# A change to a kernel

A Trainium2 kernel in raw Bass. Each change is traced through the code before it is run; then its result is given, and at the end why.

## The inputs

From the reference program:

~~~python
kernel_name = 'mk_gnn_resnorm_d4_gnn_r64_4a9d79'
~~~

The reference program's inputs, by name, type and shape:

~~~text
x: float32 [100000, 160]
src: int32 [25000]
dst: int32 [25000]
edge_attr_16: float32 [25000, 16]
edge_attr_4: float32 [25000, 4]
edge_attr_8: float32 [25000, 8]
node_vec1: float32 [100000, 1]
L0_gnn_gamma_s: float32 [64]
L0_gnn_beta_s: float32 [64]
L0_gnn_gamma_v: float32 [32]
L0_gnn_Ws_src: float32 [64, 64]
L0_gnn_Wv_src: float32 [32, 32]
L0_gnn_Ws_dst: float32 [64, 64]
L0_gnn_Wv_dst: float32 [32, 32]
L0_gnn_W_rbf: float32 [16, 224]
L0_gnn_W_alpha: float32 [96, 64]
L0_gnn_alpha_dot: float32 [1, 4, 16]
L0_gnn_Ws_val: float32 [96, 64]
L0_gnn_Wv_val: float32 [128, 32]
L0_gnn_Wg: float32 [64, 32]
L0_gnn_w2_ss: float32 [64]
L0_gnn_w2_sv: float32 [64]
L0_gnn_w2_vs: float32 [32]
L0_gnn_w2_vv0: float32 [32]
L0_gnn_w2_vv1: float32 [32]
L0_gnn_Ws_vlin: float32 [96, 64]
L0_gnn_Wv_vlin: float32 [128, 32]
L0_gnn_Wps: float32 [64, 64]
L0_gnn_Wpv: float32 [32, 32]
L1_gnn_Wsc0: float32 [64, 64]
L1_gnn_Wsc1: float32 [32, 32]
L1_gnn_Wl1_0: float32 [64, 64]
L1_gnn_Wl1_1: float32 [32, 32]
L1_gnn_Wfc1: float32 [8, 64]
L1_gnn_Wfc2: float32 [64, 64]
L1_gnn_Wfc3: float32 [64, 192]
L1_gnn_Wl2_s: float32 [96, 64]
L1_gnn_Wl2_v: float32 [96, 32]
L1_gnn_Wa: float32 [96, 1]
L2_gnn_Wfc1: float32 [16, 64]
L2_gnn_Wfc2: float32 [64, 192]
L2_gnn_Wsc0: float32 [64, 64]
L2_gnn_Wsc1: float32 [32, 32]
L2_gnn_Wl1_0: float32 [64, 64]
L2_gnn_Wl1_1: float32 [32, 32]
L2_gnn_Wl2_s: float32 [96, 64]
L2_gnn_Wl2_v: float32 [96, 32]
L2_gnn_Wa: float32 [96, 1]
L3_gnn_W_ss: float32 [64, 64]
L3_gnn_W_sv: float32 [64, 32]
L3_gnn_W_vs: float32 [32, 32]
L3_gnn_W_vv: float32 [32, 64]
L3_gnn_W_rad: float32 [160, 16]
L3_gnn_b_rad: float32 [160]
L3_gnn_L_s: float32 [64, 64]
L3_gnn_L_v: float32 [32, 32]
~~~

## The kernel

This version passes the check below. Parts that the changes do not touch are left out, as marked.

~~~python
from contextlib import ExitStack, contextmanager
import numpy as np
import concourse.bass as bass
from concourse import mybir
F32 = mybir.dt.float32
I32 = mybir.dt.int32
ALU = mybir.AluOpType
ACT = mybir.ActivationFunctionType
AX = mybir.AxisListType
P = 128
CS, CV = 64, 32
C = CS + 3 * CV
EPS = 1e-5
PAIR = 2
PLACES, NODE_PLACES = 4, 8
BODY = PLACES * PAIR
NEG = -1.0e30
ROW = C + 3
HR = 5
MW = 11
M_YA, M_Y, M_DST = 0, 4, 10
W96 = CS + CV
XN = 2 * C + 2 * CV
def cm(ap):
    return ap.rearrange("p (u c) -> p c u", c=3)
@contextmanager
def phase(nc):
    with nc.cleanup_on_exit():
        with ExitStack() as ctx:
            yield ctx
class Alloc:
    def __init__(self, nc, ctx, name, places=2):
        self.nc, self.ctx, self.name, self.places = nc, ctx, name, places
    def sb(self, name, shape, dt=F32):
        return self.ctx.enter_context(self.nc.sbuf_tensor(f"{self.name}_{name}", shape, dt))
    def ps(self, name, shape):
        return self.ctx.enter_context(self.nc.psum_tensor(f"{self.name}_{name}", shape, F32))
    def sem(self, name):
        return self.nc.alloc_semaphore(name=f"{self.name}_{name}")
    def sems(self, name, n=None):
        return [self.sem(f"{name}{b}") for b in range(n or self.places)]
    def sbs(self, name, shape, dt=F32):
        return [self.sb(f"{name}{b}", shape, dt) for b in range(self.places)]
def free(eng, sem, value):
    if not (isinstance(value, int) and value == 0):
        eng.wait_ge(sem, value)
def staged(eng, iters, front, tail, mid, last_tail=None):
    front(0)
    mid(0)
    front(1)
    tail(0)
    mid(1)
    with eng.Fori(2, iters) as i:
        front(i)
        tail(i - 1)
        mid(i)
    (last_tail or tail)(iters - 1)
def staged_late(eng, iters, front, tail, mid):
    front(0)
    mid(0)
    front(1)
    mid(1)
    tail(0)
    with eng.Fori(2, iters) as i:
        front(i)
# ... lines 66 to 71 stand in the diff
    eng.wait_ge(sem, value).then_inc(passed, 1)
def vec(ap):
    return ap.rearrange("p (c u) -> p c u", c=3)
class Tally:
    def __init__(self, sem, per):
        self.sem, self.per, self.n, self.i = sem, per, 0, 0
    def step(self, i):
        self.n, self.i = 0, i
    def done(self):
        assert self.n == self.per
    def add(self, ins, by):
        ins.then_inc(self.sem, by)
        self.n += by
    def wait(self, eng, passed):
        apart(eng, self.sem, self.i * self.per + self.n, passed)
def order_edges(nc, d):
    NT, E_pad, N = d["NT"], d["E_pad"], d["xa"].shape[0]
    given = {n: d["given_" + n] for n in ("eint", "ends", "dst_row", "src", "y", "attr16", "attr8")}
    CHUNKS = PLACES * PAIR
    CH = E_pad // CHUNKS
    LOADS, OPS = 5, 4 + 2 * CHUNKS + 2
    MOVES, BACK = 16 * (LOADS + 5), 16 * 14
    with phase(nc) as ctx:
        A = Alloc(nc, ctx, "order")
        ends, gt, worst = A.sb("ends", [P, NT, 2], I32), A.sb("gt", [P, NT]), A.sb("worst", [P, 1])
        row, worst1, flag = A.sb("row", [1, P]), A.sb("worst1", [1, 1]), A.sb("flag", [1, 1], I32)
        keys, lower = A.sb("keys", [P, E_pad], I32), A.sb("lower", [P, CH])
        own, key, ahead, mixed = (A.sb(n, [P, P], I32) for n in ("own", "key", "ahead", "mixed"))
        tri, all_ones = A.sb("tri", [P, P]), A.sb("all_ones", [P, P])
        dst, dst2, rank = (A.sb(n, [P, 1], I32) for n in ("dst", "dst2", "rank"))
        part, rankf = A.sb("part", [P, CHUNKS]), A.sb("rankf", [P, 1])
        ri, ra, ry = A.sb("ri", [P, 2], I32), A.sb("ra", [P, 24]), A.sb("ry", [P, 4])
        nx, real, d0 = (A.sb(n, [P, 1], I32) for n in ("nx", "real", "d0"))
        copied, ends_in, compared, worst_out, flag_set, passed = (
            A.sem(n) for n in ("copied", "ends_in", "compared", "worst_out", "flag_set", "passed"))
        prepared, keys_set, tri_set, ranked_moves, ranked_ops, back_moves, back_ops = (
            A.sem(n) for n in ("prepared", "keys_set", "tri_set", "ranked_moves", "ranked_ops", "back_moves", "back_ops"))
        sorted_i, sorted_a, sorted_y = (
            nc.dram_tensor(n, s, t, kind="Internal").ap() for n, s, t in (
                ("sorted_i", (E_pad + 1, 2), I32), ("sorted_a", (E_pad, 24), F32), ("sorted_y", (E_pad, 4), F32)))
        with nc.Block() as block:
            @block.sync
            def _(sp):
                sp.dma_start(ends[:, :, :], given["ends"]).then_inc(ends_in, 16)
                for n in given:
                    to, from_ = d[n], given[n]
                    if n in ("eint", "y"):
                        to, from_ = (t.rearrange("p k c -> p (k c)") for t in (to, from_))
                    sp.dma_start(to, from_).then_inc(copied, 16)
                sp.wait_ge(compared, 2)
                sp.dma_start(row[0:1, :], worst[:, 0:1], allow_slow_non_contiguous=True).then_inc(worst_out, 16)
                sp.wait_ge(copied, 16 * len(given))
            @block.vector
            def _(dve):
                dve.wait_ge(ends_in, 16)
                dve.tensor_tensor(gt[:, :], ends[:, :, 0], ends[:, :, 1], ALU.is_gt).then_inc(compared, 1)
                dve.wait_ge(compared, 1)
# ... lines 129 to 135 left out
                with dve.If(unordered != 0):
# ... lines 137 to 141 left out
                    with dve.Fori(0, NT) as t:
                        ops.step(t)
                        apart(dve, ranked_moves, t * MOVES + 16 * LOADS, passed)
                        ops.add(dve.tensor_scalar(key[:, :], own[:, :], 2.0, 1.0, ALU.mult, ALU.add), 1)
                        ops.add(dve.tensor_scalar(ahead[:, :], own[:, :], 2.0, None, ALU.mult), 1)
# ... lines 147 to 169 left out
            def _(pool):
                pool.wait_ge(flag_set, 1)
                unordered = pool.value_load(flag[0:1, 0:1], min_val=0, max_val=1)
                with pool.If(unordered != 0):
# ... lines 174 to 184 left out
                    with pool.Fori(0, NT) as t:
                        moves.step(t)
                        at = t * P
                        moves.add(pool.dma_start(own[:, :], given["dst_row"][0:1, bass.ds(at + 1, P)].partition_broadcast(P)), 16)
# ... lines 189 to 228 left out
def load_weights(nc, ctx, d):
# ... lines 230 to 361 left out
    half = tile("half", [P, PLACES, 2 * PAIR])
    big = [w[n] for n in w if n.endswith("_m") or n.endswith("_r")]
    with phase(nc) as pctx:
# ... lines 365 to 368 left out
        share, averages = A.sb("share", [P, P]), [A.ps(f"averages{k}", [P, 512]) for k in range(2)]
        zeroed, ident_done, weights_in = A.sem("zeroed"), A.sem("ident_done"), A.sem("weights_in")
        scaled, products, slots_set, averaged = A.sem("scaled"), A.sem("products"), A.sem("slots_set"), A.sem("averaged")
        slots_out = A.sem("slots_out")
        with nc.Block() as block:
            @block.gpsimd
            def _(pool):
                for t in big:
                    last = pool.memset(t[tuple(slice(None) for _ in t.shape)], 0.0)
                last.then_inc(zeroed, 1)
# ... lines 379 to 400 left out
            def _(dve):
                dve.memset(slots[:, :], d["E_pad"] + 1).then_inc(slots_set, 1)
                dve.memset(half[:, :, :], -0.5)
                dve.memset(share[:, :], 1.0 / CS)
# ... lines 405 to 423 left out
            def _(pe):
# ... lines 425 to 429 left out
                for k, t in enumerate((w["src_m"], dst_m)):
                    block_ = slice(CS * k, CS * k + CS)
                    ins = pe.matmul(averages[k][:, 0:CS], share[block_, :], t[block_, 0:CS], start=True, stop=True)
# ... lines 433 to 438 left out
def last_edges(dve, out, ends, flag, big, done, value):
    dve.tensor_tensor(flag, ends[:, :, 0], ends[:, :, 1], ALU.not_equal).then_inc(done, 1)
    dve.wait_ge(done, value + 1)
    dve.scalar_tensor_tensor(flag, ends[:, :, 0], float(-big), flag, ALU.add, ALU.mult).then_inc(done, 1)
    dve.wait_ge(done, value + 2)
    return dve.tensor_scalar(out, flag, float(big), None, ALU.add)
def centred_weights(nc, ctx, d, w):
# ... lines 446 to 452 left out
    with phase(nc) as pctx:
        B = Alloc(nc, pctx, "cws", 1)
        last = [B.sb(f"last{l}", [CV, C]) for l in sets]
# ... lines 456 to 458 left out
        mirrored, node_placed = B.sem("mirrored"), B.sem("node_placed")
        share = B.sb("share", [P, P])
        sums, means = (B.sb(n, [P, 2, len(sets)]) for n in ("sums", "means"))
        cols = [B.ps(f"cols{l}", [P, C]) for l in sets]
        loaded, zeroed, scaled, averaged, columns, ready_, placed = (
            B.sem(n) for n in ("loaded", "zeroed", "scaled", "averaged", "columns", "ready", "placed"))
        parts = [(t, P, 0, l) for l, t in enumerate(head)] + [(t, CV, 1, l) for l, t in enumerate(last)]
        with nc.Block() as block:
            @block.sync
            def _(sp):
                for l in sets:
                    if names[l]:
                        sp.dma_start(head[l][:, :], d[names[l]][0:P, :]).then_inc(loaded, 16)
                        sp.dma_start(last[l][:, :], d[names[l]][P:C, :]).then_inc(loaded, 16)
# ... lines 473 to 476 left out
                for l in sets:
                    sp.dma_start(tail[l][0:P - CV, :], head[l][CV:P, :]).then_inc(placed, 16)
                    sp.dma_start(tail[l][P - CV:P, :], last[l][:, :]).then_inc(placed, 16)
                    sp.dma_start(mid[l][CV:2 * CV, 0:C], last[l][:, :]).then_inc(placed, 16)
                    sp.dma_start(mid[l][2 * CV + 1:3 * CV + 1, C:2 * C], head[l][0:CV, :]).then_inc(placed, 16)
                sp.wait_ge(mirrored, 1)
                for l, (even, most, rest) in enumerate(((first_last, first_m, first_last_m),
                                                        (last[SECOND], second_m, second_last_m),
# ... lines 485 to 503 left out
            def _(dve):
# ... lines 505 to 510 left out
                dve.memset(share[:, :], 1.0 / C)
                dve.memset(head[ALONE][:, :], 0.0)
                dve.memset(last[ALONE][:, :], 0.0)
                dve.wait_ge(loaded, 16 * 8)
                scaled_sets = [(head[l], last[l]) for l in sets if names[l]] + [(first_head, first_last)]
# ... lines 516 to 520 left out
                for l in (THIRD, ALONE):
                    dve.tensor_tensor(head[l][:, 0:P], head[l][:, 0:P], w["ident"][:, :], ALU.add)
                    ins = dve.tensor_tensor(last[l][:, P:C], last[l][:, P:C], w["ident"][0:CV, 0:CV], ALU.add)
# ... lines 524 to 545 left out
                mirror(second_last_m, last[SECOND])
                apart_again(third_head, head[THIRD])
                apart_again(third_last, last[THIRD]).then_inc(mirrored, 1)
# ... lines 549 to 552 left out
                for k, l in enumerate((ALONE, 0)):
                    planes(both_head[:, k, :], head[l])
                    planes(both_tail[:, k, :], tail[l])
                    for g in range(PAIR):
# ... lines 557 to 559 left out
            def _(pe):
                pe.wait_ge(averaged, 1)
                for l in sets:
                    pe.matmul(cols[l][:, :], share[:, :], head[l][:, :], start=True, stop=False)
                    ins = pe.matmul(cols[l][:, :], share[0:CV, :], last[l][:, :], start=False, stop=True)
# ... lines 565 to 567 left out
def node_chain(nc, w, cw, d):
    N, NT = d["xa"].shape[0], d["NT"]
    G, NB, L, SLOTS, AHEAD = PAIR, NODE_PLACES, 3, 4, 2
# ... lines 571 to 573 left out
    iters = -(-N // step_rows)
# ... lines 575 to 579 left out
    with phase(nc) as ctx:
# ... lines 581 to 593 left out
        src, last = A.sb("src", [P, NT, 1], I32), A.sb("last", [P, NT], I32)
# ... lines 595 to 597 left out
        x_in, turned, turned_out, y_done, pre_done = (A.sems(n) for n in ("x_in", "turned", "turned_out", "y_done", "pre_done"))
        stats, u4_out, squares, out_ready, stored = (A.sems(n) for n in ("stats", "u4_out", "squares", "out_ready", "stored"))
# ... lines 600 to 603 left out
        start, passed, constants = A.sem("start"), A.sem("passed"), A.sem("constants")
        ends_in, ids_done, ring_in, ring_used = (A.sem(n) for n in ("ends_in", "ids_done", "ring_in", "ring_used"))
        src_in, last_set, last_out, asked_in, found_in, found_out = (
            A.sem(n) for n in ("src_in", "last_set", "last_out", "asked_in", "found_in", "found_out"))
        def half(h):
            return range(HALF * h, HALF * h + HALF)
        with nc.Block() as block:
            @block.sync
            def _(sp):
# ... lines 613 to 615 left out
                def load(i, b, row):
                    free(sp, centred[b], i)
                    sp.dma_start(xin[b][:, :, :], d["xp"][bass.ds(row + b * G * P, G * P), :]
                                 .rearrange("(p g) c -> p g c", g=G)).then_inc(x_in[b], 16)
                def attr_load(i, b, row):
                    free(sp, pre_done[b], 2 * i)
                    sp.dma_start(attr[b][:, :], d["attr"][bass.ds(row + b * G * P, G * P), :]
                                 .rearrange("(p g) c -> p (g c)", g=G)).then_inc(attr_in[b], 16)
                def out(i, b, row):
                    ready(sp, out_ready, i, b)
                    sp.dma_start(d["out"][bass.ds(row + b * G * P, G * P), :]
                                 .rearrange("(p g) c -> p g c", g=G), res[b][:, :, :]).then_inc(stored[b], 16)
# ... lines 628 to 643 left out
                sp.dma_start(d["LAST"], last[:, :]).then_inc(last_out, 16)
# ... lines 645 to 654 left out
                for b in range(NB):
                    sp.wait_ge(stored[b], 16 * (iters - 1))
                outs(iters - 1, last_row)
                for b in range(NB):
                    sp.wait_ge(stored[b], 16 * iters)
                sp.wait_ge(last_out, 16)
            @block.gpsimd
            def _(pool):
                top = pool.to_reg(N - 1)
                def factors(i, h):
# ... lines 665 to 671 left out
                    for b in half(h):
# ... lines 673 to 684 left out
                    for b in half(h):
# ... lines 686 to 693 left out
                    for b in half(h):
                        free(pool, out_ready[b], i)
                    apart(pool, kept[h], n, passed)
                    pool.tensor_tensor(rs[:, bs, :], safe[:, bs, :], w["half"][:, 0:HALF, 0:G], ALU.pow).then_inc(rs_ready[h], 1)
                def results(i):
                    for b in half(1):
                        free(pool, stored[b], 16 * i)
# ... lines 701 to 728 left out
                def sources_of(t, value):
                    pool.dma_start(asked[:, :], src[:, bass.ds(FIND * t, FIND), 0]).then_inc(asked_in, 16)
                    tail_(value)
# ... lines 732 to 747 left out
            def _(dve):
# ... lines 749 to 761 left out
                dve.tensor_copy(last[:, :], ids[:, :, 0]).then_inc(last_set, 1)
                def enter(i, b):
                    dve.wait_ge(x_in[b], 16 * i + 16)
# ... lines 765 to 769 left out
                def means(i, h):
                    bs = slice(HALF * h, HALF * h + HALF)
                    for b in half(h):
# ... lines 773 to 775 left out
                    for b in half(h):
# ... lines 777 to 779 left out
                def centre(i, b):
                    dve.wait_ge(meant[b // HALF], i + 1)
                    free(dve, pre_done[b], 0 if isinstance(i, int) and i == 0 else 2 * i - 1)
# ... lines 783 to 789 left out
                def advance(i, l, b):
# ... lines 791 to 794 left out
                    if not (isinstance(i, int) and i == 0):
# ... lines 796 to 799 left out
                    ins.then_inc(pre_done[b], 1)
                def statistics(i, l, b):
                    dve.wait_ge(pre_done[b], 2 * i + l)
# ... lines 803 to 807 left out
                def body(i, more=True):
                    first = isinstance(i, int) and i == 0
# ... lines 810 to 824 left out
                    if more:
                        means(i + 1, 0)
                        for b in half(0):
                            centre(i + 1, b)
                        for b in half(1):
                            enter(i + 1, b)
                        means(i + 1, 1)
                        for b in half(1):
                            centre(i + 1, b)
                    for b in half(0):
# ... lines 835 to 837 left out
                for h in range(2):
                    means(0, h)
                    for b in half(h):
# ... lines 841 to 845 left out
                for b in half(1):
                    statistics(iters - 1, 2, b)
            @block.scalar
            def _(act):
# ... lines 850 to 861 left out
                def result(i, b, k):
                    act.wait_ge(rs_ready[0], i + 1)
                    free(act, stored[b], 16 * i)
# ... lines 865 to 895 left out
                for b in half(0):
# ... lines 897 to 899 left out
            def _(pe):
                cut = slice(P - CV, 2 * P - CV)
                span = G * (C + 1) - 1
                def turn(i, l, b):
# ... lines 904 to 906 left out
                    else:
                        pe.wait_ge(pre_done[b], 2 * i + l)
# ... lines 909 to 916 left out
                def product(i, l, b):
                    s = b % SLOTS
                    pe.wait_ge(turned_out[b], L * i + l + 1)
                    if b >= SLOTS and l < 2:
                        pe.wait_ge(pre_done[b - SLOTS], 2 * i + l + 1)
                    elif b >= SLOTS:
                        pe.wait_ge(u4_out[b - SLOTS], i + 1)
                    elif l:
                        pe.wait_ge(pre_done[b + SLOTS], 2 * i + l)
# ... lines 926 to 951 left out
def source_chain(nc, w, cw, d):
    N, NT = d["xa"].shape[0], d["NT"]
    G, NB, L, SLOTS, AHEAD = PAIR, PLACES, 2, 2, 2
    STEPS = L * NB
    iters = NT // BODY
    assert iters % 2 and iters > 3
    with phase(nc) as ctx:
# ... lines 959 to 970 left out
        e_in, x_in, entered = ([A.sems(f"{n}{p}_") for p in range(2)] for n in ("e_in", "x_in", "entered"))
        meta_set = A.sems("meta_set")
        turned, turned_out, y_done, pre_done, z1_out, stats, out_ready, stored = (
            A.sems(n) for n in ("turned", "turned_out", "y_done", "pre_done", "z1_out", "stats", "out_ready", "stored"))
        parted, folded, varied, added, roots, inverse = (
            A.sem(n) for n in ("parted", "folded", "varied", "added", "roots", "inverse"))
        start, passed = A.sem("start"), A.sem("passed")
        def at(i, b):
            return (NB * i + b) * G
        def rounds(eng, body):
            body(0, 0)
            body(1, 1)
            with eng.Fori(2, iters - 1, 2) as i:
# ... lines 984 to 986 left out
        def landed(eng, sems, i, p, b, n):
            apart(eng, sems[p][b], n // 2 * (i - p) + n, passed)
        def since(i, n):
            return isinstance(i, int) and i < n
        with nc.Block() as block:
            @block.sync
            def _(sp):
# ... lines 994 to 1011 left out
                def stores(i):
                    for b in range(NB):
                        apart(sp, out_ready[b], i + 1, passed)
                        for l in range(3):
                            sp.dma_start(lanes(d[f"B{l + 1}"], at(i, b), G), xl[l][b][:, :, :]).then_inc(stored[b], 16)
# ... lines 1017 to 1036 left out
                for b in range(NB):
                    landed(sp, entered, iters - 1, 0, b, 32)
                    landed(sp, entered, iters - 2, 1, b, 32)
                    sp.wait_ge(stored[b], 48 * iters)
            @block.gpsimd
            def _(pool):
                top = pool.to_reg(N - 1)
                def gathers(i, p):
                    for b in range(NB):
                        if not since(i, 2):
                            landed(pool, entered, i - 2, p, b, 32)
                            pool.wait_ge(pre_done[b], 2 * (i - 1))
                        landed(pool, e_in, i, p, b, 64)
                        for k in range(G):
                            pool.indirect_dma_start(
                                xin[p][b][:, k, :], None, d["xa"],
                                bass.IndirectOffsetOnAxis(ap=eint[p][b][:, k, 0:1], axis=0),
                                bounds_check=top, oob_is_err=False).then_inc(x_in[p][b], 16)
                rounds(pool, gathers)
            @block.vector
            def _(dve):
# ... lines 1058 to 1062 left out
                def describe(i, p, b):
                    m = meta[p][b]
                    landed(dve, e_in, i, p, b, 64)
                    landed(dve, x_in, i, p, b, 32)
                    dve.tensor_tensor(m[:, :, M_YA:M_YA + 4], m[:, :, M_Y:M_Y + 4],
                                      xin[p][b][:, :, C:C + 1].to_broadcast([P, G, 4]), ALU.mult).then_inc(meta_set[b], 1)
                def advance(i, p, l, b):
# ... lines 1070 to 1082 left out
                    ins.then_inc(pre_done[b], 1)
                def statistics(i, p, l, b):
                    if l:
                        dve.wait_ge(pre_done[b], 2 * i + l)
# ... lines 1087 to 1136 left out
            def _(act):
# ... lines 1138 to 1151 left out
                def results(i, p, s):
# ... lines 1153 to 1155 left out
                    act.wait_ge(pre_done[b], 2 * i + 2)
                    free(act, stored[b], 48 * i)
# ... lines 1158 to 1161 left out
                def body(i, p):
                    more = not (isinstance(i, int) and i == iters - 1)
# ... lines 1164 to 1185 left out
            def _(pe):
                cut = slice(P - CV, 2 * P - CV)
                span = G * (C + 1) - 1
                def turn(i, p, l, b):
                    s = b % SLOTS
                    if l == 0:
                        landed(pe, x_in, i, p, b, 32)
                    else:
                        pe.wait_ge(pre_done[b], 2 * i + 1)
# ... lines 1195 to 1202 left out
                def product(i, l, b):
# ... lines 1204 to 1206 left out
                    if l:
                        pe.wait_ge(*((pre_done[b - SLOTS], 2 * i + 2) if b >= SLOTS else (pre_done[b + SLOTS], 2 * i + 1)))
# ... lines 1209 to 1211 left out
                    else:
                        if b >= SLOTS:
                            pe.wait_ge(pre_done[b - SLOTS], 2 * i + 1)
                            pe.wait_ge(z1_out[b - SLOTS], i + 1)
                        elif not since(i, 1):
                            pe.wait_ge(pre_done[b + SLOTS], 2 * i - 1)
                            pe.wait_ge(z1_out[b + SLOTS], i)
                        for k, (own, wm) in enumerate(((first, cw["both_head"]), (second, cw["both_tail"]))):
                            pe.matmul(b_zy[s][:, k, 0:2 * C], shared, cw["both_mid"][:, k, :, :].rearrange("p a c -> p (a c)"),
                                      start=True, stop=False)
                            ins = pe.matmul(b_zy[s][:, k, 0:2 * C], own, wm[:, :, :].rearrange("p a c -> p (a c)"),
                                            start=False, stop=True)
                    ins.then_inc(y_done[b], 1)
                def body(i, p):
                    more = not (isinstance(i, int) and i == iters - 1)
# ... lines 1227 to 1240 left out
def attend0(nc, w, d):
    NT, N = d["NT"], d["xa"].shape[0]
    iters = NT // BODY
    K = PAIR
    ORDER = (1, 0)
    assert iters > 5 and K == len(ORDER)
    with phase(nc) as ctx:
# ... lines 1248 to 1250 left out
        attr, late = A.sbs("attr", [P, K * P]), A.sbs("late", [P, K, 6])
# ... lines 1252 to 1278 left out
        h_done, e_out, d_a, d_b, h_ready, stored = (A.sems(n) for n in ("h_done", "e_out", "d_a", "d_b", "h_ready", "stored"))
        start, cleared, passed = A.sem("start"), A.sem("cleared"), A.sem("passed")
# ... lines 1281 to 1287 left out
        def there(i):
            return not isinstance(i, int) or 0 <= i < iters
        def slots(eng, *tasks):
# ... lines 1291 to 1298 left out
            with eng.Fori(2, iters - 2) as i:
# ... lines 1300 to 1302 left out
        def behind(eng, sems, i, b, off, per=1, less=0):
            at, place = pair(i, b, off)
            if there(at):
                eng.wait_ge(sems[place], per * at + per - less)
        with nc.Block() as block:
            @block.sync
            def _(sp):
# ... lines 1310 to 1321 left out
                def late_loads(i, b):
                    free(sp, h_ready[b], i)
                    sp.dma_start(late[b][:, :, :], lanes(d["meta"], tile(i, b), K)[:, :, M_Y:M_Y + 6]).then_inc(late_in[b], 16)
                def stores(i, b):
                    ready(sp, h_ready, i, b)
                    at = pos(i, b)
                    sp.dma_start(lanes(d["H0"], tile(i, b), K), h[b][:, :, :]).then_inc(stored[b], 16)
                    sp.dma_start(d["A0"][:, bass.ds(at, K * P)], vt[b][0:HR, K * P:2 * K * P]).then_inc(stored[b], 16)
                sp.wait_ge(cleared, 1)
                slots(sp, (row_loads, 5), (attr_loads, 3), (edge_loads, 1), (late_loads, -2), (stores, -4))
                for b in range(PLACES):
                    sp.wait_ge(stored[b], 32 * iters)
            @block.gpsimd
            def _(pool):
# ... lines 1336 to 1344 left out
                def factors(i, b):
# ... lines 1346 to 1352 left out
                    pool.tensor_tensor(rs[b][:, :, :], ve[b][:, :, :], w["half"][:, 0:2, :], ALU.pow).then_inc(scl[b], 1)
# ... lines 1354 to 1363 left out
            def _(dve):
# ... lines 1365 to 1439 left out
                def messages(i, b):
                    n = i + 1
                    y = late[b]
# ... lines 1443 to 1449 left out
                    free(dve, stored[b], 32 * i)
# ... lines 1451 to 1465 left out
            def _(act):
# ... lines 1467 to 1500 left out
                def values_out(i, b):
                    act.wait_ge(v_turned[b], i + 1)
                    free(act, stored[b], 32 * i)
# ... lines 1504 to 1581 left out
def soften0(nc, w, d):
    NT, E_pad = d["NT"], d["E_pad"]
    CH = BODY * P
    NCH = E_pad // CH
    R = HR * NCH
    assert R <= P and CH * NCH == E_pad
    with phase(nc) as ctx:
# ... lines 1589 to 1603 left out
        in_, ready_, ends_done, carry_done, cols_done, exp_done, al_turned, al_out = (
            A.sem(n) for n in ("in", "ready", "ends", "carry", "cols", "exp", "al_turned", "al_out"))
        v, stored = A.sem("v"), A.sem("stored")
        with nc.Block() as block:
            @block.sync
            def _(sp):
# ... lines 1610 to 1616 left out
                sp.dma_start(d["AL"], al[:, :, :, :].rearrange("p c k h -> p (c k h)")).then_inc(stored, 16)
                sp.wait_ge(stored, 16)
# ... lines 1619 to 1687 left out
            def _(pe):
                ident = w["ident"]
                last, first = slice(CH - 1, CH), slice(0, 1)
                for k, (t, cont, at, row, from_) in enumerate((
                        (run0, cont_f, last, rows_f, 3 * P - 1), (top0, cont_b, first, rows_b, 2 * P + 1),
                        (sum0, cont_f, last, rows_s, 3 * P - 1), (den0, cont_b, first, rows_d, 2 * P + 1))):
# ... lines 1694 to 1704 left out
class Runs:
    def __init__(self, A):
        self.row = A.sbs("row", [P, PAIR * P + 1], I32)
        self.eq, self.ind = A.sbs("eq", [P, PAIR, P]), A.sbs("ind", [P, PAIR, P])
        self.done = A.sems("runs")
    def load(self, sp, d, at, b, sem):
        sp.dma_start(self.row[b][:, :], d["dst_row"][0:1, bass.ds(at, PAIR * P + 1)]
                     .partition_broadcast(P)).then_inc(sem, 16)
    def matrices(self, eng, b, dst_col):
        rows = self.row[b][:, 1:PAIR * P + 1].rearrange("p (k e) -> p k e", k=PAIR)
        before_ = self.row[b][:, 0:PAIR * P].rearrange("p (k e) -> p k e", k=PAIR)[:, :, 0:1]
        eng.tensor_tensor(self.eq[b][:, :, :], rows, dst_col.to_broadcast([P, PAIR, P]), ALU.is_equal)
        eng.tensor_tensor(self.ind[b][:, :, :], rows, before_.to_broadcast([P, PAIR, P]),
                          ALU.is_equal).then_inc(self.done[b], 1)
class Norm:
    def __init__(self, A):
        K = PAIR
# ... lines 1722 to 1726 left out
        self.passed = A.sem("n_passed")
    def vector(self, dve, i, pre, pre_ready):
        for b in range(PLACES):
            dve.wait_ge(pre_ready[b], i + 1)
            for k in range(PAIR):
                ins = dve.bn_stats(self.st[b][:, k, :], pre[b][:, k, :])
            ins.then_inc(self.stats[b], 1)
            if b % 2:
                free(dve, self.nbd[b // 2], i)
                for o in (b - 1, b):
                    apart(dve, self.stats[o], i + 1, self.passed)
                    for k in range(PAIR):
                        ins = dve.bn_aggr(self.mv[:, o, k, :], self.st[o][:, k, :])
                    ins.then_inc(self.aggr[o], 1)
    def pool_factors(self, pool, i, applied, half):
        for a in range(2):
            bs = slice(2 * a, 2 * a + 2)
            for b in (2 * a, 2 * a + 1):
                free(pool, applied[b], i)
                apart(pool, self.aggr[b], i + 1, self.passed)
            pool.tensor_scalar(self.ve[:, bs, :], self.mv[:, bs, :, 1], EPS, None, ALU.add)
            pool.tensor_scalar(self.nm[:, bs, :], self.mv[:, bs, :, 0], -1.0, None, ALU.mult).then_inc(self.scl[a], 1)
            apart(pool, self.scl[a], 2 * i + 1, self.passed)
            pool.tensor_tensor(self.rs[:, bs, :], self.ve[:, bs, :], half[:, bs, :], ALU.pow).then_inc(self.scl[a], 1)
            apart(pool, self.scl[a], 2 * i + 2, self.passed)
            pool.tensor_tensor(self.nb[:, bs, :], self.nm[:, bs, :], self.rs[:, bs, :], ALU.mult).then_inc(self.nbd[a], 1)
    def scalar_apply(self, act, b, k, out, pre):
        return act.activation(out, pre, ACT.Identity, bias=self.nb[:, b, k:k + 1], scale=self.rs[:, b, k:k + 1])
def update0(nc, w, d):
    NT = d["NT"]
    iters, K = NT // BODY, PAIR
    with phase(nc) as ctx:
        A = Alloc(nc, ctx, "upd", PLACES)
        h, x0, eint = A.sbs("h", [P, K, C]), A.sbs("x0", [P, K, C + 1]), A.sbs("eint", [P, K, 4], I32)
        alpha, share, ar = A.sbs("alpha", [P, K, HR]), A.sbs("share", [P, K, HR]), A.sbs("ar", [P, K, 1])
        ha, gm, gr = A.sbs("ha", [P, K, C]), A.sbs("gm", [P, K, P]), A.sbs("gr", [P, K, P])
        pre, x1 = A.sbs("pre", [P, K, C]), A.sbs("x1", [P, K, ROW])
        runs, norm = Runs(A), Norm(A)
        b_s, b_y = ([A.ps(f"{n}{b}", [P, K, 256]) for b in range(PLACES)] for n in ("b_s", "b_y"))
        in_, x_in = A.sems("in"), A.sems("x_in")
        ha_done, seg_done, g_done, y_done, pre_done, x1_s, x1_v, stored = (
            A.sems(n) for n in ("ha", "seg", "g", "y", "pre", "x1_s", "x1_v", "stored"))
        h_in, ar_done = A.sems("h_in"), A.sems("ar_done")
        g_half, start, passed = A.sems("g_half"), A.sem("start"), A.sem("passed")
        def tile(i, b):
            return (PLACES * i + b) * K
        def pos(i, b):
            return tile(i, b) * P
        def shares(i, b):
            return d["AL"][:, bass.ds((PLACES * i + b) * K * HR, K * HR)]
        with nc.Block() as block:
            @block.sync
            def _(sp):
                def early(i):
                    for b in range(PLACES):
                        free(sp, runs.done[b], i)
                        at = pos(i, b)
                        sp.dma_start(eint[b][:, :, :], lanes(d["eint"], tile(i, b), K)).then_inc(in_[b], 16)
                        runs.load(sp, d, at, b, in_[b])
                def messages(i):
                    for b in range(PLACES):
                        free(sp, ha_done[b], i)
                        sp.dma_start(h[b][:, :, :], lanes(d["H0"], tile(i, b), K)).then_inc(h_in[b], 16)
                        sp.dma_start(alpha[b][:, :, :].rearrange("p k h -> p (k h)"), shares(i, b)).then_inc(h_in[b], 16)
# ... lines 1791 to 1796 stand in the diff
                    for b in range(PLACES):
                        ready(sp, x1_s, i, b)
                        ready(sp, x1_v, i, b)
                        sp.dma_start(tiles_of(d["D1"], pos(i, b), K), x1[b][:, :, :]).then_inc(stored[b], 16)
                early(0)
                messages(0)
                late(0)
                early(1)
# ... lines 1805 to 1823 stand in the diff
                dve.memset(gr[-1][:, :, :], 0.0).then_inc(start, 1)
                dve.wait_ge(start, 1)
                def sums(i):
                    n = i + 1
                    for b in range(PLACES):
                        free(dve, g_done[b], i)
                        dve.wait_ge(in_[b], 32 * n)
                        runs.matrices(dve, b, eint[b][:, :, 1:2])
                def messages(i):
                    n = i + 1
                    for b in range(PLACES):
                        dve.wait_ge(h_in[b], 32 * n)
                        al = alpha[b][:, :, 0:4]
                        dve.tensor_tensor(ha[b][:, :, 0:CS].rearrange("p k (h u) -> p k h u", h=4),
                                          h[b][:, :, 0:CS].rearrange("p k (h u) -> p k h u", h=4),
                                          al.unsqueeze(3).to_broadcast([P, K, 4, 16]), ALU.mult)
                        for k in range(K):
                            ins = dve.tensor_tensor(ha[b][:, k, CS:C].rearrange("p (c h u) -> p c h u", c=3, h=4),
                                                    h[b][:, k, CS:C].rearrange("p (c h u) -> p c h u", c=3, h=4),
                                                    al[:, k, :].unsqueeze(1).unsqueeze(3).to_broadcast([P, 3, 4, 8]), ALU.mult)
                        ins.then_inc(ha_done[b], 1)
                    for b in range(PLACES):
                        dve.wait_ge(seg_done[b], n)
                        for k in range(K):
                            if k:
                                dve.wait_ge(g_half[b], n)
                            elif b:
                                dve.wait_ge(g_done[b - 1], n)
                            else:
                                free(dve, g_done[-1], i)
                            pb, pk = (b, 0) if k else (b - 1, K - 1)
                            dve.scalar_tensor_tensor(gm[b][:, k, :], runs.ind[b][:, k, :], gm[pb][:, pk, P - 1:P],
                                                     b_s[b][:, k, 0:P], ALU.mult, ALU.add)
                            dve.scalar_tensor_tensor(gr[b][:, k, :], runs.ind[b][:, k, :], gr[pb][:, pk, P - 1:P],
                                                     b_s[b][:, k, P:2 * P], ALU.mult,
                                                     ALU.add).then_inc((g_done if k else g_half)[b], 1)
                def update(i):
                    n = i + 1
# ... lines 1862 to 1867 stand in the diff
                            ins = dve.scalar_tensor_tensor(pre[b][:, k, CS:C].rearrange("p (c u) -> p c u", c=3),
                                                           cm(x0[b][:, k, CS:C]), 2.0,
                                                           b_y[b][:, k, CS:C].rearrange("p (c u) -> p c u", c=3),
# ... lines 1871 to 1884 stand in the diff
                def body(i):
                    for b in range(PLACES):
                        act.wait_ge(norm.nbd[b // 2], i + 1)
                        free(act, stored[b], 16 * i)
                        for k in range(K):
                            ins = norm.scalar_apply(act, b, k, x1[b][:, k, 0:C], pre[b][:, k, :])
                        ins.then_inc(x1_s[b], 1)
                body(0)
                with act.Fori(1, iters) as i:
                    body(i)
            @block.tensor
            def _(pe):
                def body(i):
                    n = i + 1
                    for b in range(PLACES):
                        pe.wait_ge(ha_done[b], n)
                        pe.wait_ge(runs.done[b], n)
                        free(pe, g_done[b], i)
                        for k in range(K):
                            pe.matmul(b_s[b][:, k, 0:P], ha[b][:, k, 0:P], runs.eq[b][:, k, :], start=True, stop=True)
                            ins = pe.matmul(b_s[b][:, k, P:2 * P], ha[b][:, k, C - P:C], runs.eq[b][:, k, :],
                                            start=True, stop=True)
                        ins.then_inc(seg_done[b], 1)
                    for b in range(PLACES):
                        pe.wait_ge(g_done[b], n)
                        free(pe, pre_done[b], i)
                        for k in range(K):
                            pe.matmul(b_y[b][:, k, 0:P], gm[b][:, k, :], w["out0_m"][:, :], start=True, stop=True)
                            ins = pe.matmul(b_y[b][:, k, P:C], gr[b][:, k, :], w["out0_tail_r"][:, :], start=True, stop=True)
                        ins.then_inc(y_done[b], 1)
                body(0)
                with pe.Fori(1, iters) as i:
                    body(i)
def source_rows(pool, d, l, b, xs, slot, sem, top):
    for k in range(PAIR):
        pool.indirect_dma_start(xs[b][:, k, :], None, d[f"D{l}"],
                                bass.IndirectOffsetOnAxis(ap=slot[b][:, k:k + 1], axis=0),
                                bounds_check=top, oob_is_err=False).then_inc(sem[b], 16)
def conv(nc, w, d, l):
    NT, E_pad = d["NT"], d["E_pad"]
    iters, K = NT // BODY, PAIR
    FIN = 8 if l == 1 else 16
    S3, S64 = [P, K, 3, CV], [P, K, 3, CS]
    with phase(nc) as ctx:
        A = Alloc(nc, ctx, f"l{l}", PLACES)
        xs, meta = A.sbs("xs", [P, K, ROW]), A.sbs("meta", [P, K, MW])
        attr = [A.sb(f"attr{a}", [P, K * P]) for a in range(2)]
        slot = A.sbs("slot", [P, K], I32)
        xd = A.sbs("xd", [P, K, ROW])
        sm, dm = A.sbs("sm", [P, 2 * K * P]), A.sbs("dm", [P, 2 * K * P])
        g1, g2 = ([A.sb(f"{n}{a}", [P, K * P]) for a in range(2)] for n in ("g1", "g2"))
        we = A.sbs("we", [P, K, 192])
        p1, p2, q, dt = A.sbs("p1", [P, K, 128]), A.sbs("p2", [P, K, 96]), A.sbs("q", [P, K, 96]), A.sbs("dt", [P, K, CV])
        mid, g, ta = A.sbs("mid", [P, K, 4 * W96]), A.sbs("g", [P, K, 3 * P]), A.sbs("ta", [P, K])
        s1, pre, xo = A.sbs("s1", [P, K, C]), A.sbs("pre", [P, K, C]), A.sbs("xo", [P, K, ROW])
        runs, norm = Runs(A), Norm(A)
        bank = [A.ps(f"bank{k}", [P, 512]) for k in range(8)]
# ... lines 1942 to 1945 left out
        in_, src_in, row_in, xd_in, stored = A.sems("in"), A.sems("src_in"), A.sems("row_in"), A.sems("xd_in"), A.sems("stored")
# ... lines 1947 to 1951 left out
        d_turned, d_out, y_done, s1_done, pre_done, xo_s, xo_v = (
            A.sems(n) for n in ("d_turned", "d_out", "y_done", "s1", "pre", "xo_s", "xo_v"))
        q_sem, start, cleared, passed = A.sems("q_sem"), A.sem("start"), A.sem("cleared"), A.sem("passed")
# ... lines 1955 to 1958 left out
        with nc.Block() as block:
            @block.sync
            def _(sp):
# ... lines 1962 to 1977 left out
                def late(i):
                    for b in range(PLACES):
                        free(sp, xo_v[b], i)
                        sp.dma_start(xd[b][:, :, :], tiles_of(d[f"D{l}"], pos(i, b), K)).then_inc(xd_in[b], 16)
                def stores(i):
                    for b in range(PLACES):
                        ready(sp, xo_s, i, b)
                        ready(sp, xo_v, i, b)
                        sp.dma_start(tiles_of(d[f"D{l + 1}"], pos(i, b), K), xo[b][:, :, :]).then_inc(stored[b], 16)
# ... lines 1987 to 1989 left out
                late(0)
                source_loads(1)
                with sp.Fori(1, iters - 1) as i:
                    edge_loads(i)
                    source_loads(i + 1)
                    late(i)
                    stores(i - 1)
                edge_loads(iters - 1)
                late(iters - 1)
                stores(iters - 2)
                stores(iters - 1)
                for b in range(PLACES):
                    sp.wait_ge(stored[b], 16 * iters)
            @block.gpsimd
            def _(pool):
# ... lines 2005 to 2011 left out
                norm.pool_factors(pool, 0, xo_s, w["half"][:, :, 0:PAIR])
                with pool.Fori(2, iters) as i:
                    gathers(i)
                    norm.pool_factors(pool, i - 1, xo_s, w["half"][:, :, 0:PAIR])
                norm.pool_factors(pool, iters - 1, xo_s, w["half"][:, :, 0:PAIR])
            @block.vector
            def _(dve):
# ... lines 2019 to 2067 left out
                def update(i):
                    n = i + 1
                    for b in range(PLACES):
# ... lines 2071 to 2085 left out
                        ins.then_inc(pre_done[b], 1)
                    norm.vector(dve, i, pre, pre_done)
                    for b in range(PLACES):
                        free(dve, stored[b], 16 * i)
# ... lines 2090 to 2092 left out
            def _(act):
# ... lines 2094 to 2114 left out
                def results(i):
                    n = i + 1
                    for b in range(PLACES):
                        act.wait_ge(norm.nbd[b // 2], n)
                        free(act, stored[b], 16 * i)
                        for k in range(K):
                            ins = norm.scalar_apply(act, b, k, xo[b][:, k, 0:C], pre[b][:, k, :])
# ... lines 2122 to 2124 left out
            def _(pe):
# ... lines 2126 to 2147 left out
                def messages(i):
                    n = i + 1
                    for b in range(PLACES):
# ... lines 2151 to 2157 left out
                        else:
                            free(pe, pre_done[-1], i)
# ... lines 2160 to 2192 left out
                def update(i, fronts=None):
                    n = i + 1
                    fronts = i + 2 if fronts is None else fronts
                    for b in range(PLACES):
                        pe.wait_ge(d_out[b], n)
                        if b >= 2:
                            pe.wait_ge(pre_done[b - 2], n)
# ... lines 2200 to 2217 left out
def conv3(nc, w, d):
    NT, E_pad, N = d["NT"], d["E_pad"], d["xa"].shape[0]
    iters, K = NT // BODY, PAIR
    S3, S64 = [P, K, 3, CV], [P, K, 3, CS]
    with phase(nc) as ctx:
# ... lines 2223 to 2225 left out
        xd, last = A.sbs("xd", [P, K, ROW]), A.sbs("last", [P, K], I32)
# ... lines 2227 to 2232 left out
        runs, norm = Runs(A), Norm(A)
        banks = A.ps("banks", [P, 8, 512])
        half = [banks[:, k, :].rearrange("p (k e) -> p k e", k=K) for k in range(8)]
        b_t, b_g, b_f = (banks[:, 0, :], banks[:, 2, :]), (half[1], half[3]), (banks[:, 2:4, :], banks[:, 6:8, :])
        b_d = banks[:, 0, :], banks[:, 1, :]
        b_s, b_y = (half[4], half[5]), (half[6], half[7])
        in_, src_in, row_in, xd_in, stored = A.sems("in"), A.sems("src_in"), A.sems("row_in"), A.sems("xd_in"), A.sems("stored")
# ... lines 2240 to 2243 left out
        d_turned, d_out, y_done, pre_done, xo_done = (A.sems(n) for n in ("d_turned", "d_out", "y", "pre", "xo"))
        last_in = A.sems("last_in")
        start, passed = A.sem("start"), A.sem("passed")
# ... lines 2247 to 2250 left out
        with nc.Block() as block:
            @block.sync
            def _(sp):
# ... lines 2254 to 2268 left out
                def late(i):
                    for b in range(PLACES):
                        free(sp, pre_done[b], i)
                        sp.dma_start(xd[b][:, :, :], tiles_of(d["D3"], pos(i, b), K)).then_inc(xd_in[b], 16)
# ... lines 2273 to 2275 left out
                late(0)
                source_loads(1)
                with sp.Fori(1, iters - 1) as i:
                    edge_loads(i)
                    source_loads(i + 1)
                    late(i)
                edge_loads(iters - 1)
                late(iters - 1)
            @block.gpsimd
            def _(pool):
# ... lines 2286 to 2290 left out
                def scatters(i):
                    for b in range(PLACES):
                        free(pool, stored[b], 32 * i)
                        pool.dma_start(last[b][:, :], d["LAST"][:, bass.ds(tile(i, b), K)]).then_inc(last_in[b], 16)
                    for b in range(PLACES):
                        pool.wait_ge(last_in[b], 16 * i + 16)
                        apart(pool, xo_done[b], i + 1, passed)
                        for k in range(K):
                            pool.indirect_dma_start(
                                d["out"], bass.IndirectOffsetOnAxis(
                                    ap=last[b][:, k:k + 1], axis=0),
                                xo[b][:, k, :], None, bounds_check=top_node, oob_is_err=False).then_inc(stored[b], 16)
                gathers(0)
                gathers(1)
                norm.pool_factors(pool, 0, xo_done, w["half"][:, :, 0:PAIR])
                with pool.Fori(2, iters) as i:
                    gathers(i)
                    scatters(i - 2)
                    norm.pool_factors(pool, i - 1, xo_done, w["half"][:, :, 0:PAIR])
                scatters(iters - 2)
                norm.pool_factors(pool, iters - 1, xo_done, w["half"][:, :, 0:PAIR])
                scatters(iters - 1)
                for b in range(PLACES):
                    pool.wait_ge(stored[b], 32 * iters)
            @block.vector
            def _(dve):
# ... lines 2317 to 2364 left out
                def update(i):
                    n = i + 1
                    for b in range(PLACES):
# ... lines 2368 to 2370 left out
                        dve.tensor_tensor(pre[b][:, :, :], b_y[b % 2][:, :, 0:C], xd[b][:, :, 0:C], ALU.add).then_inc(pre_done[b], 1)
                    norm.vector(dve, i, pre, pre_done)
                staged(dve, iters, matrices, update, messages)
            @block.scalar
            def _(act):
# ... lines 2376 to 2387 left out
                def results(i):
                    n = i + 1
                    for b in range(PLACES):
                        act.wait_ge(norm.nbd[b // 2], n)
                        free(act, stored[b], 32 * i)
                        for k in range(K):
                            norm.scalar_apply(act, b, k, xo[b][:, k, 0:CS], pre[b][:, k, 0:CS])
                            ins = norm.scalar_apply(act, b, k, cm(xo[b][:, k, CS:C]), vec(pre[b][:, k, CS:C]))
# ... lines 2396 to 2398 left out
            def _(pe):
# ... lines 2400 to 2425 left out
                def messages(i):
                    n = i + 1
                    pe.wait_ge(gt_out[-1], n)
                    for b in range(PLACES):
# ... lines 2430 to 2432 left out
                        elif b:
                            free(pe, pre_done[-1], i)
# ... lines 2435 to 2455 left out
                def update(i):
                    n = i + 1
                    for b in range(PLACES):
                        pe.wait_ge(d_out[b], n)
                        pe.wait_ge(g_done[b], n)
                        pe.wait_ge(*((pre_done[b - 2], n) if b >= 2 else (f_used[-1], n)))
# ... lines 2462 to 2470 left out
def build(nc, ins, out):
    d = dict(ins)
    d["out"] = out
    NT = d["ends"].shape[1]
# ... lines 2475 to 2508 left out
def layout(inputs):
# ... lines 2510 to 2513 left out
    NT = -(-E // (BODY * P)) * BODY
# ... lines 2515 to 2519 left out
    d0, dp, sp = padded(dst, 0), padded(dst, N), padded(src, 0)
# ... lines 2521 to 2573 left out
~~~

## The check

Each version is built for the chip and then run in the instruction-level simulator with its race detector on. The run must end, and the outputs must be finite and agree with the reference within bounds. A version can fail by a data race, a semaphore race, a deadlock, NaN or inf, wrong values, a read of memory that it has not written, or a refusal by the build. The simulator fills memory that was never written with NaN and refuses most reads of bytes that still belong to an earlier tile.

## Change 1, to the kernel above

~~~diff
--- before.py
+++ after.py
@@ -66,6 +66,9 @@
         mid(i)
         tail(i - 1)
     tail(iters - 1)
+def free_apart(eng, sem, value, passed):
+    if not (isinstance(value, int) and value == 0):
+        apart(eng, sem, value, passed)
 def ready(eng, sems, i, b):
     eng.wait_ge(sems[b], i + 1)
 def apart(eng, sem, value, passed):
@@ -1791,6 +1794,7 @@
                 def late(i):
                     for b in range(PLACES):
                         free(sp, x1_v[b], i)
+                        free_apart(sp, pre_done[b], i, passed)
                         sp.dma_start(x0[b][:, :, :], lanes(d["D0"], tile(i, b), K)).then_inc(x_in[b], 16)
                         sp.dma_start(share[b][:, :, :].rearrange("p k h -> p (k h)"), shares(i, b)).then_inc(x_in[b], 16)
                 def stores(i):
@@ -1805,19 +1809,34 @@
                 with sp.Fori(1, iters - 1) as i:
                     messages(i)
                     early(i + 1)
+                    late(i)
                     stores(i - 1)
-                    late(i)
                 messages(iters - 1)
+                late(iters - 1)
                 stores(iters - 2)
-                late(iters - 1)
                 stores(iters - 1)
                 for b in range(PLACES):
                     sp.wait_ge(stored[b], 16 * iters)
             @block.gpsimd
             def _(pool):
-                norm.pool_factors(pool, 0, x1_s, w["half"][:, :, 0:PAIR])
+                def attributes(i):
+                    n = i + 1
+                    for b in range(PLACES):
+                        free(pool, stored[b], 16 * i)
+                        apart(pool, x_in[b], 32 * n, passed)
+                        own = x0[b][:, :, C:C + 1]
+                        pool.tensor_tensor(ar[b][:, :, :], own, share[b][:, :, 4:5], ALU.mult).then_inc(ar_done[b], 1)
+                        pool.tensor_copy(x1[b][:, :, C:C + 1], own)
+                        pool.tensor_tensor(x1[b][:, :, C + 1:C + 2], own, own, ALU.mult)
+                        apart(pool, ar_done[b], n, passed)
+                        pool.tensor_tensor(x1[b][:, :, C + 2:C + 3], ar[b][:, :, :], ar[b][:, :, :],
+                                           ALU.mult).then_inc(x1_v[b], 1)
+                def last(i):
+                    attributes(i)
+                    norm.pool_factors(pool, i, x1_s, w["half"][:, :, 0:PAIR])
+                last(0)
                 with pool.Fori(1, iters) as i:
-                    norm.pool_factors(pool, i, x1_s, w["half"][:, :, 0:PAIR])
+                    last(i)
             @block.vector
             def _(dve):
                 dve.memset(gm[-1][:, :, :], 0.0)
@@ -1862,6 +1881,7 @@
                     for b in range(PLACES):
                         dve.wait_ge(y_done[b], n)
                         dve.wait_ge(x_in[b], 32 * n)
+                        free(dve, x1_s[b], i)
                         dve.scalar_tensor_tensor(pre[b][:, :, 0:CS], x0[b][:, :, 0:CS], 2.0, b_y[b][:, :, 0:CS],
                                                  ALU.mult, ALU.add)
                         for k in range(K):
@@ -1871,14 +1891,6 @@
                                                            ALU.mult, ALU.add)
                         ins.then_inc(pre_done[b], 1)
                     norm.vector(dve, i, pre, pre_done)
-                    for b in range(PLACES):
-                        free(dve, stored[b], 16 * i)
-                        dve.tensor_tensor(ar[b][:, :, :], x0[b][:, :, C:C + 1], share[b][:, :, 4:5], ALU.mult).then_inc(ar_done[b], 1)
-                        dve.tensor_copy(x1[b][:, :, C:C + 1], x0[b][:, :, C:C + 1])
-                        dve.tensor_tensor(x1[b][:, :, C + 1:C + 2], x0[b][:, :, C:C + 1], x0[b][:, :, C:C + 1], ALU.mult)
-                        dve.wait_ge(ar_done[b], n)
-                        dve.tensor_tensor(x1[b][:, :, C + 2:C + 3], ar[b][:, :, :], ar[b][:, :, :],
-                                          ALU.mult).then_inc(x1_v[b], 1)
                 staged(dve, iters, sums, update, messages)
             @block.scalar
             def _(act):
~~~

### Trace

1. The diff, in its order.
   - The helper `free_apart` is added: it skips integer 0, otherwise it calls `apart`.
   - Sync, `late(i)`: a second wait, on `pre_done[b]` at `i`, increments `passed`. It guards the DMAs into `x0[b]` and `share[b]`.
   - Sync, loop and ending: `late(i)` now precedes `stores(i-1)`.
   - Pool: `attributes(i)` touches `x0`, `share`, `ar`, `x1` columns C to C+2, `ar_done` and `x1_v`, and runs before `pool_factors(i)`.
   - Vector, `update`: `free(dve, x1_s[b], i)` is added before `pre[b]` is written.
   - Vector: the attribute block is removed, with its waits on `stored` and `ar_done`.

2. Names and operands.
   - `free_apart` calls `apart`, a module function resolved at call time. `passed`, `ar_done`, `x1_v`, `share` and `ar` are all created in `update0`.
   - `own` is `x0[b][:, :, C:C+1]`, [128, 2, 1], the last column of a [128, 2, C+1] tile. `share[..., 4:5]` and `ar` have the same shape. `x1` has ROW = C+3 columns, so C+2:C+3 is inside.
   - All are fp32 in SBUF. The Trainium skill's GPSIMD reference bars PSUM for this engine and lists `tensor_copy`; Pool multiplies with `tensor_tensor` already stand in `pool_factors`. No tile is added.

3. Can `late(i)` overwrite `x0` or `share` while they are read?
   - The readers of `x0` for trip i-1 are the vector `update(i-1)`, which ends in `ins.then_inc(pre_done[b], 1)`, and the Pool block, which ends in `.then_inc(x1_v[b], 1)`. `share` is read by Pool alone.
   - Trip 1: `x1_v[b] >= 1` and `pre_done[b] >= 1`, each given by the trip-0 readers. A middle trip 5 needs 5 and 5; the last needs iters-1 of each.
   - `x1_v` sits on the last of four Pool instructions. Each Q7 core takes its instructions in order, and an instruction completes when all eight are done, so the copy and the square are done too. Both sets of readers are covered.

4. Removing the vector block and moving `late` drops an indirect order. Before, `update(i)` waited for `x_in[b] >= 32(i+1)`; that came from `late(i)`, issued after `stores(i-1)` had waited for `x1_s[b] >= i`. This kept `pre[b]` safe from ScalarE's reads. Does anything replace it?
   - ScalarE reads `pre[b]` in `body(i-1)` and increments `x1_s[b]` to i on its last instruction.
   - The new `free(dve, x1_s[b], i)` stands before the first write of `pre[b]`. At i = 1 it needs 1, at i = 5 it needs 5. At i = 0 nothing has read it.
   - `st[b]` is reused too: `bn_aggr(i-1)` reads it and `bn_stats(i)` rewrites it. `x1_s >= i` follows `nbd >= i`, which follows Pool's wait on `aggr >= i`. The replacement covers this as well.

5. `x1` now has two writers, ScalarE (columns 0:C) and Pool (C:C+3), on different bytes.
   - Both wait for `stored[b]` at 16i before rewriting; the store of trip i-1 must have landed for that value.
   - The store waits for `ready(sp, x1_s, i, b)` and `ready(sp, x1_v, i, b)`. The vector engine no longer writes `x1`.

6. `ar` on Pool. The write increments `ar_done` to n, and `apart(pool, ar_done[b], n, passed)` precedes the read. The next trip's write follows `stored[b] >= 16i`, whose store followed `x1_v[b] >= i`, the increment of the earlier read. Both directions are ordered by semaphores.

7. Could shared counts be met by the wrong increments?
   - `x_in[b]` gets 16 + 16 per trip. Two DMAs share it, but both waiters ask for the whole 32n. The DMAs of trip n+1 start only after `x1_v >= n`, behind Pool's wait, and `pre_done >= n`, behind the vector wait. With `x1_v` alone the vector wait could still be pending; the added wait closes that.
   - `stored[b]`: Pool's and ScalarE's waits at 16i precede `x1_v` and `x1_s` reaching i+1, which the next store needs.
   - `ar_done` and `x1_v` come from Pool only, `x1_s` from ScalarE only, `pre_done` from the vector engine only.
   - `passed` gets increments from Sync and Pool. No printed line of `update0` waits on it.

8. Does the new order deadlock? Start with `iters` large.
   - Sync: `early(0)`, `messages(0)`, `late(0)`, `early(1)`. Vector: sums(0), messages(0), sums(1), update(0), messages(1). Pool: attributes(0) needs `x_in` 32, given by `late(0)`; factors(0) needs `aggr` 1, from update(0).
   - Trip 1: `messages(1)` needs `ha_done` 1; `early(2)` needs `runs.done` 2 from sums(1), fed by `early(1)`. `late(1)` needs `x1_v` 1 and `pre_done` 1: attributes(0) and update(0), neither of which waits for trip 1. Then `stores(0)` needs `x1_s` 1: factors(0), then ScalarE body(0).
   - Pool attributes(1) waits for `stored` 16, which needs ScalarE body(0), which needs factors(0), already earlier on Pool. Its `x_in` 64 comes from `late(1)`.
   - Middle trip i: `late(i)` needs attributes(i-1), which waits for `stored` 16(i-1) from `stores(i-2)`, issued one trip earlier, and for `x_in` 32i from `late(i-1)`. It also needs update(i-1), which waits for `x1_s` i-1: body(i-2), after factors(i-2), ahead of attributes(i-1) on Pool. Sums(i), ahead of update(i-1), needs `early(i)`, issued in trip i-1.
   - `norm.vector` in update(i) waits for `nbd` i, from factors(i-1); that precedes attributes(i).

9. The end and the PE. The loop stops at iters-2, having issued `early(iters-1)`. Then `messages(iters-1)`, `late(iters-1)`, `stores(iters-2)`, `stores(iters-1)` follow. `late(iters-1)` needs counts iters-1 from trip iters-2, whose stored wait needs `stores(iters-3)`, issued in the last loop trip. PE waits on `ha_done`, `runs.done`, `g_done` and `pre_done`, whose increments did not move; body(i) needs `pre_done` i, and update(i-1) precedes messages(i) on the vector queue. Every edge points backward.

10. Norm buffers. `mv` is rewritten after `free(dve, self.nbd[b // 2], i)`, and `rs`, `nb` after Pool's wait on `x1_s` at i. Neither relied on the old place of `late`. Values: the same products and copy as before, on `x0` and `share` after `x_in` reaches 32n, so no unwritten bytes are read.

11. Weighing. No fault follows from the printed lines. The riskiest new access is the vector write of `pre[b]` after `late` moved ahead of `stores`; `free(dve, x1_s[b], i)` closes it. The next riskiest, the reload of `x0` with two reading engines, is closed by `free_apart(sp, pre_done[b], i, passed)` beside the wait on `x1_v`. The version is expected to pass.

Verdict before the run: it passes the check (chance of passing: 90 in 100).

### Result

The version passed the check. It also gave the right result on a Trainium2 chip.

## Why change 1 passed

A near version failed with a data race:

~~~text
RaceCondition: Single-core race (core 0)
WRITE(upd_pre0) without proper synchronization with prior op READ(upd_pre0) which is Activation instruction #5771, but this WRITE is only synchronized with Activation instructions through #5770.
Prior Instruction I-10764 : ACT Activation wait:S[upd_n_nbd0]>=1 out=[dt.float32@upd_x10_set:[[326, 128], [1, 160]]] in=[dt.float32@upd_pre0_set:[[320, 128], [1, 160]], dt.float32@upd_n_nb_set:[[8, 128], [1, 1]], dt.float32@upd_n_rs_set:[[8, 128], [1, 1]], 0] func=ActivationFunctionType.Identity 
[cut]
~~~

From that version to this one:

~~~diff
--- before.py
+++ after.py
@@ -1882,4 +1882,5 @@
                         dve.wait_ge(y_done[b], n)
                         dve.wait_ge(x_in[b], 32 * n)
+                        free(dve, x1_s[b], i)
                         dve.scalar_tensor_tensor(pre[b][:, :, 0:CS], x0[b][:, :, 0:CS], 2.0, b_y[b][:, :, 0:CS],
                                                  ALU.mult, ALU.add)
~~~

The most exposed place is the rewrite of `pre[b]` by the vector `update(i)`, which must follow ScalarE's reads in its `body(i-1)`. In the passing kernel an indirect chain ordered them. `stores(i-1)` waited for `x1_s[b]` at i, `late(i)` came after it on Sync, and `update(i)` waited for `x_in[b]` at 32(i+1), which only that `late(i)` completes. This change puts `late(i)` ahead of `stores(i-1)`. The values that remain, `x_in`, `y_done` and `pre_done`, do not depend on ScalarE having read trip i-1.

The near version lacked only `free(dve, x1_s[b], i)`. Its message names a write of `upd_pre0` not synchronized with the read by Activation #5771. That instruction waits `S[upd_n_nbd0]>=1` and reads 160 columns of `pre` in `norm.scalar_apply`, so it is likely ScalarE's `body(0)` at place 0. The printed part of the message names no writing instruction; the `scalar_tensor_tensor` into `pre[b]` in `update(1)` is likely it.

With the line, trip 1 waits for `x1_s[b]` at 1, incremented by the last ScalarE instruction of `body(0)` for that place. The deciding rule, that one engine's rewrite must be synchronized through another engine's last read, comes from the message. The Trainium skill's overview supports it: engines synchronize only through semaphores.

The trace in hindsight. The forecast was right. Step 4 decided it: it found the order lost by moving `late` and named `free(dve, x1_s[b], i)` as its replacement, and the near version's race on `upd_pre0` confirms that. The pass settles for the simulator the reload of `x0` with two reading engines in step 3 and the deadlock walk of steps 8 and 9. The chip run gave the right result. A version without the `pre_done` wait in `late` is not run. No step rested on left-out lines.

To carry over. When a load is moved ahead of a store on an issuing queue, list every buffer whose reuse was ordered through the store's waits and the load's completion, and check that each rewriting engine is still ordered after the last reader.
